# A change to a kernel

A Trainium2 kernel in Tile. Each change is traced through the code before it is run; then its result is given, and at the end why.

## The inputs

From the reference program:

~~~python
kernel_name = 'mk_sandwich_d1_jaxref_r8_e9f66d'
~~~

The reference program's inputs, by name, type and shape:

~~~text
L0_attn_x: float32 [1, 2048, 256]
L0_attn_wq_codes: float32 [256, 2048]
L0_attn_wq_scales: float32 [8, 2048]
L0_attn_bq: float32 [2048]
L0_attn_wk_codes: float32 [256, 2048]
L0_attn_wk_scales: float32 [8, 2048]
L0_attn_bk: float32 [2048]
L0_attn_wv_codes: float32 [256, 2048]
L0_attn_wv_scales: float32 [8, 2048]
L0_attn_bv: float32 [2048]
L0_attn_wo_codes: float32 [2048, 256]
L0_attn_wo_scales: float32 [64, 256]
L0_attn_bo: float32 [256]
L0_ffn_Wr: float32 [256, 8]
L0_ffn_Wg: float32 [8, 256, 176]
L0_ffn_Wu: float32 [8, 256, 176]
L0_ffn_Wd: float32 [8, 176, 256]
~~~

## The kernel

This version passes the check below.

~~~python
from contextlib import ExitStack
import concourse.bass as bass
import concourse.tile as tile
from concourse import bass_isa, mybir
from concourse.masks import make_identity
from concourse._compat import with_exitstack
F32 = mybir.dt.float32
F32R = mybir.dt.float32r
BF = mybir.dt.bfloat16
HP = mybir.dt.float16
I32 = mybir.dt.int32
U32 = mybir.dt.uint32
AF = mybir.ActivationFunctionType
ALU = mybir.AluOpType
AX = mybir.AxisListType
PSUM = bass.MemoryType.PSUM
DRAM = bass.MemoryType.DRAM
S = 2048
D = 256
NH = 16
F = NH * 128
NT = S // 128
E = 8
I = 176
EI = E * I
NCH = EI // 128
EPS = 1e-5
ISQ = 1.0 / 128.0 ** 0.5
XS = 1024.0
PS = 16384.0
@with_exitstack
def sandwich(
    ctx: ExitStack,
    tc: tile.TileContext,
    x: bass.AP,
    wq_codes: bass.AP,
    wq_scales: bass.AP,
    bq: bass.AP,
    wk_codes: bass.AP,
    wk_scales: bass.AP,
    bk: bass.AP,
    wv_codes: bass.AP,
    wv_scales: bass.AP,
    bv: bass.AP,
    wo_codes: bass.AP,
    wo_scales: bass.AP,
    bo: bass.AP,
    wr: bass.AP,
    wg: bass.AP,
    wu: bass.AP,
    wd: bass.AP,
    sel: bass.AP,
    out: bass.AP,
):
    nc = tc.nc
    const = ctx.enter_context(tc.tile_pool(name="const", bufs=1))
    dram = ctx.enter_context(tc.tile_pool(name="dram", bufs=1, space=DRAM))
    ot_d = [dram.tile([128, NH, 2, 512], HP, name=f"ot_d{b}") for b in range(4)]
    nhalf = const.tile([128, 4], F32)
    nc.gpsimd.memset(nhalf, -0.5)
    bqT = const.tile([128, NH], F32)
    bkT = const.tile([128, NH], F32)
    sig = const.tile([128, 4], F32)
    def rstd_of(mv, n, pool):
        v = pool.tile([128, n], F32, name="ln_v")
        nc.vector.tensor_scalar(v, mv[:, :, 1], EPS, None, ALU.add)
        r = pool.tile([128, n], F32, name="ln_r")
        nc.gpsimd.tensor_tensor(r, v, nhalf[:, :n], ALU.pow)
        return r
    small = ctx.enter_context(tc.tile_pool(name="small", bufs=4))
    attn_ctx = ExitStack()
    xpool = attn_ctx.enter_context(tc.tile_pool(name="xT", bufs=1))
    xnT = xpool.tile([128, NT, 4, 128], HP)
    wpool = attn_ctx.enter_context(tc.tile_pool(name="w", bufs=2))
    stage = attn_ctx.enter_context(tc.tile_pool(name="stage", bufs=1))
    def load_w(g, which, stage):
        codes, scales = {
            "q": (wq_codes, wq_scales),
            "k": (wk_codes, wk_scales),
            "v": (wv_codes, wv_scales),
        }[which]
        cols = bass.ts(g, 512)
        sc = stage.tile([128, 2, 512], F32, name="st_s")
        sv = scales.rearrange("(kc b) n -> b kc n", b=4)
        for b in range(4):
            nc.gpsimd.dma_start(
                out=sc[32 * b : 32 * b + 32],
                in_=sv[b : b + 1, :, cols].to_broadcast([32, 2, 512]),
            )
        cd = stage.tile([128, 2, 512], F32, name="st_c")
        nc.gpsimd.dma_start(
            out=cd, in_=codes.rearrange("(kc p) n -> p kc n", p=128)[:, :, cols]
        )
        if which == "v":
            nc.gpsimd.tensor_scalar(sc, sc, sig[:, 1:2], 1.0, ALU.mult, ALU.mult)
        else:
            nc.gpsimd.tensor_scalar(sc, sc, 1.0 / XS, 1.0, ALU.mult, ALU.mult)
        w = wpool.tile([128, 2, 512], BF, name="w" + which)
        nc.gpsimd.tensor_tensor(w, cd, sc, ALU.mult)
        return w
    W = {}
    def get_w(g, pool):
        if g < NH // 4 and g not in W:
            W[g] = {w: load_w(g, w, pool) for w in ("k", "q", "v")}
    psS = attn_ctx.enter_context(tc.tile_pool(name="psS", bufs=3, space=PSUM))
    psA = attn_ctx.enter_context(tc.tile_pool(name="psA", bufs=1, space=PSUM))
    kqv = attn_ctx.enter_context(tc.tile_pool(name="kqv", bufs=2))
    soft = attn_ctx.enter_context(tc.tile_pool(name="soft", bufs=2))
    with tc.tile_pool(name="start", bufs=2) as st:
        smax = st.tile([128, 128], F32, bufs=1)
        nc.scalar.dma_start(
            out=smax, in_=wv_scales.rearrange("b (c n) -> (b c) n", n=128)
        )
        xv = x.rearrange("b (c t p) d -> p (b c) t d", p=128, t=4)
        xts = []
        for c in range(4):
            xt = st.tile([128, 4, D], F32, name="xt")
            nc.sync.dma_start(out=xt, in_=xv[:, c])
            xts.append(xt)
            if c == 0:
                nc.scalar.dma_start(out=bqT, in_=bq.rearrange("(h p) -> p h", p=128))
                nc.scalar.dma_start(out=bkT, in_=bk.rearrange("(h p) -> p h", p=128))
                sm = st.tile([128, 4], F32, bufs=1)
                nc.vector.tensor_reduce(sm[:, 0:1], smax, AX.X, ALU.max)
                nc.vector.tensor_scalar(sm[:, 1:2], sm[:, 0:1], 1e-30, None, ALU.max)
                nc.gpsimd.partition_all_reduce(
                    sm[:, 2:3], sm[:, 1:2], 128, bass_isa.ReduceOp.max
                )
                nc.vector.tensor_scalar(
                    sm.bitcast(I32)[:, 3:4],
                    sm.bitcast(I32)[:, 2:3],
                    0x7F800000,
                    None,
                    ALU.bitwise_and,
                )
                nc.vector.tensor_scalar(
                    sig[:, 2:3], sm[:, 3:4], 0.125, None, ALU.mult
                )
                nc.vector.reciprocal(sig[:, 0:1], sig[:, 2:3])
                nc.vector.tensor_scalar(
                    sig[:, 1:2], sig[:, 0:1], 1.0 / XS, None, ALU.mult
                )
            mv = st.tile([128, 4, 2], F32, name="mv")
            for t in range(4):
                bs = st.tile([128, 6], F32, name="bs", bufs=4)
                nc.vector.bn_stats(bs, xt[:, t, :])
                nc.vector.bn_aggr(mv[:, t, :], bs)
            r = rstd_of(mv, 4, st)
            r2 = st.tile([128, 4], F32, name="r2")
            nc.vector.tensor_scalar(r2, r, XS, None, ALU.mult)
            xn = st.tile([128, 4, D], F32, name="xn")
            for t in range(4):
                nc.vector.tensor_scalar(
                    xn[:, t, :], xt[:, t, :], mv[:, t, 0:1], r2[:, t : t + 1],
                    ALU.subtract, ALU.mult,
                )
            xhl = st.tile([128, 4, 2, D], HP, name="xhl")
            nc.scalar.copy(xhl[:, :, 0, :], xn)
            nc.vector.tensor_tensor(xhl[:, :, 1, :], xn, xhl[:, :, 0, :], ALU.subtract)
            nc.sync.dma_start_transpose(
                out=xnT[:, 4 * c : 4 * c + 4].rearrange("p t j q -> p (t j) q"),
                in_=xhl.rearrange("p t l d -> p (t l d)"),
            )
        get_w(0, st)
    pt = attn_ctx.enter_context(tc.tile_pool(name="pt", bufs=2))
    K = {}
    Q = {}
    V = {}
    def proj_qk(which, h, b):
        w = W[h // 4][which]
        bias = (bqT if which == "q" else bkT)[:, h : h + 1]
        ps = psA.tile([128, 512], F32, name="pj")
        col = bass.ts(h % 4, 128)
        n = 0
        for kc in range(2):
            for hl in range(2):
                nc.tensor.matmul(
                    ps, w[:, kc, col], xnT[:, 4 * b : 4 * b + 4, hl * 2 + kc, :],
                    start=(n == 0), stop=(n == 3),
                )
                n += 1
        t = kqv.tile([128, 2, 512], F32R, name=which + "T", bufs=8 if which == "k" else 2)
        nc.scalar.activation(t[:, 0, :], ps, AF.Identity, bias=bias)
        nc.vector.scalar_tensor_tensor(
            t[:, 1, :], ps, bias, t[:, 0, :].bitcast(F32), ALU.add, ALU.subtract
        )
        (Q if which == "q" else K)[(h, b)] = t
    def proj_v(p, t0, n):
        w = W[p // 2]["v"]
        col = bass.ts(p % 2, 256)
        ps = psA.tile([128, 512], F32, name="pj")
        for j in range(n):
            i = 0
            for kc in range(2):
                for hl in range(2):
                    nc.tensor.matmul(
                        ps[:, bass.ts(j, 256)], xnT[:, t0 + j, hl * 2 + kc, :],
                        w[:, kc, col], start=(i == 0), stop=(i == 3),
                    )
                    i += 1
        if t0 % 4 == 0:
            V[(p, t0 // 4)] = kqv.tile([128, 2, 4, 256], HP, name="v", bufs=7)
        v = V[(p, t0 // 4)]
        sl = slice(t0 % 4, t0 % 4 + n)
        psv = ps[:, : n * 256].rearrange("p (t d) -> p t d", d=256)
        nc.scalar.copy(v[:, 0, sl, :], psv)
        nc.vector.tensor_tensor(v[:, 1, sl, :], psv, v[:, 0, sl, :], ALU.subtract)
    PT = {}
    def scores_half(h, t, half, m):
        q = Q[(h, t // 4)]
        qc = bass.ts(t % 4, 128)
        s = psS.tile([128, 2, 512], F32, name="s")
        for j in range(2):
            k = K[(h, 2 * half + j)]
            nc.tensor.matmul(s[:, j, :], q[:, 0, qc], k[:, 0, :], start=True, stop=False)
            nc.tensor.matmul(s[:, j, :], q[:, 0, qc], k[:, 1, :], start=False, stop=False)
        for j in range(2):
            k = K[(h, 2 * half + j)]
            nc.tensor.matmul(s[:, j, :], q[:, 1, qc], k[:, 0, :], start=False, stop=True)
        nc.vector.tensor_reduce(
            m[:, half : half + 1], s.rearrange("p a b -> p (a b)"), AX.X, ALU.max
        )
        return s
    def negmax(m):
        nc.vector.tensor_scalar(
            m[:, 2:3], m[:, 0:1], m[:, 1:2], -ISQ, ALU.max, ALU.mult
        )
    def softmax(h, t, ss, m):
        p = soft.tile([128, S], F32, name="p")
        for half in range(2):
            nc.scalar.activation(
                p[:, bass.ts(half, 1024)], ss[half].rearrange("p a b -> p (a b)"),
                AF.Exp, bias=m[:, 2:3], scale=ISQ, accum_out=m[:, 3 + half : 4 + half],
            )
        return p
    def high_part(h, t, m, p):
        nc.vector.tensor_scalar(
            m[:, 5:6], m[:, 3:4], m[:, 4:5], 1.0 / PS, ALU.add, ALU.mult
        )
        nc.vector.reciprocal(m[:, 6:7], m[:, 5:6])
        hl = soft.tile([128, 2, S], HP, name="hl")
        nc.scalar.activation(hl[:, 0, :], p, AF.Copy, scale=m[:, 6:7])
        if t % 4 == 0:
            PT[(h, t // 4)] = pt.tile([128, 4, 32, 128], HP, name="pt")
        nc.sync.dma_start_transpose(
            out=PT[(h, t // 4)][:, t % 4, 0:16, :], in_=hl[:, 0, :]
        )
        return hl
    def low_part(h, t, m, p, hl, half):
        c = bass.ts(half, 1024)
        nc.vector.scalar_tensor_tensor(
            hl[:, 1, c], p[:, c], m[:, 6:7], hl[:, 0, c], ALU.mult, ALU.subtract
        )
        if half == 1:
            nc.sync.dma_start_transpose(
                out=PT[(h, t // 4)][:, t % 4, 16:32, :], in_=hl[:, 1, :]
            )
    pvps = {}
    def pv_part(h, b, c0, c1):
        d = PT[(h, b)]
        if c0 == 0:
            pvps[(h, b)] = psA.tile([128, 512], F32, name="pv")
        ps = pvps[(h, b)]
        dc = bass.ts(h % 2, 128)
        for c in range(c0, c1):
            v = V[(h // 2, c // 4)]
            vh, vl = v[:, 0, c % 4, dc], v[:, 1, c % 4, dc]
            nc.tensor.matmul(ps, vh, d[:, :, c, :], start=(c == 0), stop=False)
            nc.tensor.matmul(ps, vh, d[:, :, 16 + c, :], start=False, stop=False)
            nc.tensor.matmul(ps, vl, d[:, :, c, :], start=False, stop=(c == 15))
        if c1 == 16:
            o = soft.tile([128, 2, 512], HP, name="o")
            nc.scalar.activation(o[:, 0, :], ps, AF.Copy, scale=1.0 / PS)
            nc.vector.scalar_tensor_tensor(
                o[:, 1, :], ps, 1.0 / PS, o[:, 0, :], ALU.mult, ALU.subtract
            )
            nc.gpsimd.dma_start(out=ot_d[b][:, h], in_=o)
    proj_qk("q", 0, 0)
    for b in range(4):
        proj_qk("k", 0, b)
    for u in range(2):
        proj_v(0, 2 * u, 2)
    FILL = {0: ("q", 0, 1), 2: ("k", 1, 0), 4: ("q", 0, 2), 6: ("k", 1, 1),
            8: ("q", 0, 3), 10: ("k", 1, 2), 12: ("q", 1, 0), 14: ("k", 1, 3)}
    LAG = 6
    NS = NH * NT
    prev = None
    for g in range(NS + LAG + 4):
        h, t = divmod(g, NT)
        pvb, pvq = divmod(g - LAG, 4)
        pvh, pvb = divmod(pvb, 4)
        do_pv = 0 <= g - LAG < NS
        ss = []
        if g < NS:
            m = small.tile([128, 8], F32, name="m")
            for half in range(2):
                ss.append(scores_half(h, t, half, m))
        if do_pv:
            pv_part(pvh, pvb, 4 * pvq, 4 * pvq + 4)
        if g < NS:
            negmax(m)
        if prev is not None:
            low_part(*prev, 0)
        if g < NS:
            p = softmax(h, t, ss, m)
            if t in FILL:
                kind, dh, b = FILL[t]
                if h + dh < NH:
                    proj_qk(kind, h + dh, b)
            if h == 0 and t < 6:
                proj_v(0, 4 + 2 * t, 2)
            elif h % 2 == 0 and t in (3, 5, 7, 8) and h > 0:
                proj_v(h // 2, 12 + (3, 5, 7, 8).index(t), 1)
            elif h % 2 == 0 and t in (9, 11, 13, 15) and h + 2 < NH:
                proj_v(h // 2 + 1, (t - 9) // 2, 1)
            elif h % 2 == 1 and t % 2 == 1 and h + 1 < NH:
                proj_v((h + 1) // 2, 4 + t // 2, 1)
        cur = None
        if g < NS:
            cur = (h, t, m, p, high_part(h, t, m, p))
        if prev is not None:
            low_part(*prev, 1)
        prev = cur
        if g < NS:
            if t == 8 and h % 4 == 0:
                get_w(h // 4 + 1, stage)
    attn_ctx.close()
    tw = ctx.enter_context(tc.tile_pool(name="tw", bufs=1))
    ident = tw.tile([128, 128], F32)
    make_identity(nc, ident)
    ident_h = tw.tile([128, 128], HP)
    nc.vector.tensor_copy(ident_h, ident)
    iota8 = tw.tile([128, 8], F32)
    nc.gpsimd.iota(iota8, [[1, 8]], base=0, channel_multiplier=0,
                   allow_small_or_imprecise_dtypes=True)
    crow = tw.tile([128, D], F32)
    wo = tw.tile([128, NH, D], BF)
    gw = tw.tile([128, 2, 2, EI], F32R)
    uw = tw.tile([128, 2, 2, EI], F32R)
    dw = tw.tile([128, 2, NCH, D], F32R)
    rw = tw.tile([128, 2, 2, E], F32R)
    selt = tw.tile([16, EI], HP)
    x1 = tw.tile([128, NT, D], F32)
    nc.scalar.dma_start(out=selt, in_=sel)
    p_gu = ctx.enter_context(tc.tile_pool(name="p_gu", bufs=2, space=PSUM))
    p_c = ctx.enter_context(tc.tile_pool(name="p_c", bufs=1, space=PSUM))
    p_d = ctx.enter_context(tc.tile_pool(name="p_d", bufs=1, space=PSUM))
    p_t = ctx.enter_context(tc.tile_pool(name="p_t", bufs=1, space=PSUM))
    with tc.tile_pool(name="tw0", bufs=1) as t0:
        scb = t0.tile([128, NH, D], F32)
        cdo = t0.tile([128, NH, D], F32)
        so = wo_scales.rearrange("(h b) n -> b h n", b=4)
        for b in range(4):
            nc.scalar.dma_start(
                out=scb[32 * b : 32 * b + 32],
                in_=so[b : b + 1].to_broadcast([32, NH, D]),
            )
        nc.sync.dma_start(out=cdo, in_=wo_codes.rearrange("(h p) n -> p h n", p=128))
        for hh in range(4):
            sl = slice(4 * hh, 4 * hh + 4)
            nc.vector.tensor_tensor(wo[:, sl], cdo[:, sl], scb[:, sl], ALU.mult)
        bvT = t0.tile([128, NH], F32)
        nc.scalar.dma_start(out=bvT, in_=bv.rearrange("(h p) -> p h", p=128))
        bob = t0.tile([128, D], F32)
        nc.scalar.dma_start(out=bob, in_=bo.partition_broadcast(128))
        bv3 = t0.tile([128, NH, 3], BF)
        res = t0.tile([128, 2, NH], F32)
        nc.vector.tensor_copy(bv3[:, :, 0], bvT)
        nc.vector.tensor_tensor(res[:, 0], bvT, bv3[:, :, 0], ALU.subtract)
        nc.vector.tensor_copy(bv3[:, :, 1], res[:, 0])
        nc.vector.tensor_tensor(res[:, 1], res[:, 0], bv3[:, :, 1], ALU.subtract)
        nc.vector.tensor_copy(bv3[:, :, 2], res[:, 1])
        pb = p_t.tile([128, 512], F32, name="tp")
        for h in range(NH):
            nc.tensor.matmul(
                pb[:3, :D], bv3[:, h, :], wo[:, h, :], start=(h == 0), stop=(h == NH - 1)
            )
        b3 = t0.tile([3, D], F32)
        nc.vector.tensor_copy(b3, pb[:3, :D])
        one3 = t0.tile([3, 128], F32)
        nc.gpsimd.memset(one3, 1.0)
        pb2 = p_t.tile([128, 512], F32, name="tp")
        nc.tensor.matmul(pb2[:, :D], one3, b3, start=True, stop=True)
        nc.vector.tensor_tensor(crow, pb2[:, :D], bob, ALU.add)
    with tc.tile_pool(name="tw1", bufs=1) as t1:
        for src, dst in ((wg, gw), (wu, uw)):
            stg = t1.tile([128, 2, EI], F32, name="stg")
            for kc in range(2):
                nc.scalar.dma_start(
                    out=stg[:, kc].rearrange("p (e i) -> p e i", e=E),
                    in_=src.rearrange("e (kc p) i -> kc p e i", p=128)[kc],
                )
                nc.scalar.copy(dst[:, 0, kc], stg[:, kc])
                nc.vector.tensor_tensor(
                    dst[:, 1, kc], stg[:, kc], dst[:, 0, kc].bitcast(F32), ALU.subtract
                )
        stg = t1.tile([128, NCH, D], F32, name="stg")
        nc.scalar.dma_start(
            out=stg, in_=wd.rearrange("e i d -> (e i) d").rearrange("(c p) d -> p c d", p=128)
        )
        nc.scalar.copy(dw[:, 0], stg)
        nc.vector.tensor_tensor(dw[:, 1], stg, dw[:, 0].bitcast(F32), ALU.subtract)
        rst = t1.tile([128, 2, E], F32)
        nc.scalar.dma_start(out=rst, in_=wr.rearrange("(kc p) e -> p kc e", p=128))
        nc.vector.tensor_copy(rw[:, 0], rst)
        nc.vector.tensor_tensor(rw[:, 1], rst, rw[:, 0].bitcast(F32), ALU.subtract)
    tp = ctx.enter_context(tc.tile_pool(name="tp", bufs=2))
    hpool = ctx.enter_context(tc.tile_pool(name="hp", bufs=3))
    XT = {}
    CT = {}
    def out_proj(b):
        oin = []
        for j in range(4):
            oi = tp.tile([128, 4, 2, 512], HP, name="oi", bufs=4)
            nc.sync.dma_start(out=oi, in_=ot_d[b][:, 4 * j : 4 * j + 4])
            oin.append(oi)
        xt = tp.tile([128, 4, D], F32, name="xt")
        nc.sync.dma_start(
            out=xt, in_=x.rearrange("b (c t p) d -> p (b c) t d", p=128, t=4)[:, b]
        )
        at = tp.tile([128, 4, D], F32, name="at", bufs=1)
        mv = tp.tile([128, 4, 2], F32, name="mv")
        for t in range(4):
            ps = p_t.tile([128, 512], F32, name="tp")
            n = 0
            for h in range(NH):
                for hl in range(2):
                    nc.tensor.matmul(
                        ps[:, :D], oin[h // 4][:, h % 4, hl, bass.ts(t, 128)], wo[:, h, :],
                        start=(n == 0), stop=(n == 2 * NH - 1),
                    )
                    n += 1
            nc.vector.scalar_tensor_tensor(
                at[:, t, :], ps[:, :D], sig[:, 2:3], crow, ALU.mult, ALU.add
            )
            bs = tp.tile([128, 6], F32, name="bs", bufs=4)
            nc.vector.bn_stats(bs, at[:, t, :])
            nc.vector.bn_aggr(mv[:, t, :], bs)
        r = rstd_of(mv, 4, tp)
        mv2 = tp.tile([128, 4, 2], F32, name="mv2")
        for t in range(4):
            x1t = x1[:, 4 * b + t, :]
            nc.vector.tensor_scalar(
                at[:, t, :], at[:, t, :], mv[:, t, 0:1], r[:, t : t + 1],
                ALU.subtract, ALU.mult,
            )
            nc.vector.tensor_tensor(x1t, at[:, t, :], xt[:, t, :], ALU.add)
            bs = tp.tile([128, 6], F32, name="bs", bufs=4)
            nc.vector.bn_stats(bs, x1t)
            nc.vector.bn_aggr(mv2[:, t, :], bs)
        r2 = rstd_of(mv2, 4, tp)
        xn = tp.tile([128, 4, D], F32, name="xn2", bufs=1)
        xT = tp.tile([128, 2, 2, 512], F32R, name="xT")
        for t in range(4):
            nc.vector.tensor_scalar(
                xn[:, t, :], x1[:, 4 * b + t, :], mv2[:, t, 0:1], r2[:, t : t + 1],
                ALU.subtract, ALU.mult,
            )
        for kc in range(2):
            ps = p_t.tile([128, 512], F32, name="tp")
            for t in range(4):
                nc.tensor.transpose(ps[:, bass.ts(t, 128)], xn[:, t, bass.ts(kc, 128)], ident)
            nc.scalar.copy(xT[:, 0, kc], ps)
            nc.vector.tensor_tensor(
                xT[:, 1, kc], ps, xT[:, 0, kc].bitcast(F32), ALU.subtract
            )
        XT[b] = xT
        ps = p_t.tile([128, 512], F32, name="tp")
        for t in range(4):
            n = 0
            tc_ = bass.ts(t, 128)
            for kc in range(2):
                for a, w in ((0, 0), (0, 1), (1, 0)):
                    nc.tensor.matmul(
                        ps[:, 8 * t : 8 * t + 8], xT[:, a, kc, tc_], rw[:, w, kc, :],
                        start=(n == 0), stop=(n == 5),
                    )
                    n += 1
        lg = tp.tile([128, 4, 8], F32, name="lg")
        nc.vector.tensor_copy(lg, ps[:, :32].rearrange("p (t e) -> p t e", e=8))
        mx = tp.tile([128, 4, 8], F32, name="mx")
        ix = tp.tile([128, 4, 8], U32, name="ix")
        for t in range(4):
            nc.vector.max(mx[:, t, :], lg[:, t, :])
            nc.vector.max_index(ix[:, t, :], mx[:, t, :], lg[:, t, :])
        ixf = tp.tile([128, 4, 2], F32, name="ixf")
        nc.vector.tensor_copy(ixf, ix[:, :, 0:2])
        w12 = tp.tile([128, 4, 2], F32, name="w12")
        d12 = tp.tile([128, 4, 2], F32, name="d12")
        nc.vector.tensor_tensor(d12[:, :, 0], mx[:, :, 0], mx[:, :, 1], ALU.subtract)
        nc.vector.tensor_tensor(d12[:, :, 1], mx[:, :, 1], mx[:, :, 0], ALU.subtract)
        nc.scalar.activation(w12, d12, AF.Sigmoid)
        cw = tp.tile([128, 4, 2, 8], F32, name="cw")
        chl = tp.tile([128, 4, 16], HP, name="chl")
        for t in range(4):
            for j in range(2):
                nc.vector.tensor_scalar(
                    cw[:, t, j, :], iota8, ixf[:, t, j : j + 1], w12[:, t, j : j + 1],
                    ALU.is_equal, ALU.mult,
                )
        c32 = tp.tile([128, 4, 8], F32, name="c32")
        nc.vector.tensor_tensor(c32, cw[:, :, 0, :], cw[:, :, 1, :], ALU.add)
        nc.vector.tensor_scalar(c32, c32, 4096.0, None, ALU.mult)
        nc.vector.tensor_copy(chl[:, :, 0:8], c32)
        nc.vector.tensor_tensor(chl[:, :, 8:16], c32, chl[:, :, 0:8], ALU.subtract)
        pc = p_t.tile([16, 512], HP, name="tp")
        for t in range(4):
            nc.tensor.transpose(pc[:, bass.ts(t, 128)], chl[:, t, :], ident_h)
        cT = tp.tile([16, 512], HP, name="cT")
        nc.vector.tensor_copy(cT, pc)
        CT[b] = cT
    def ffn(b, mid):
        xT, cT = XT[b], CT[b]
        dps = p_d.tile([128, 4, D], F32, name="dps")
        hs = {}
        def down(c):
            hh = hs.pop(c)
            for t in range(4):
                tc_ = bass.ts(t, 128)
                nc.tensor.matmul(dps[:, t, :], hh[:, 0, tc_], dw[:, 0, c], start=(c == 0 and t % 2 == 0), stop=False)
                nc.tensor.matmul(dps[:, t, :], hh[:, 0, tc_], dw[:, 1, c], start=False, stop=False)
                nc.tensor.matmul(dps[:, t, :], hh[:, 1, tc_], dw[:, 0, c], start=False, stop=(c == NCH - 1 and t % 2 == 1))
        for c in range(NCH):
            cs = bass.ts(c, 128)
            pss = []
            for nm, w in (("g", gw), ("u", uw)):
                ps = p_gu.tile([128, 512], F32, name=nm)
                n = 0
                for kc in range(2):
                    for a, wl in ((0, 0), (1, 0), (0, 1)):
                        nc.tensor.matmul(
                            ps, w[:, wl, kc, cs], xT[:, a, kc, :],
                            start=(n == 0), stop=(n == 5),
                        )
                        n += 1
                pss.append(ps)
            pc = p_c.tile([128, 512], F32, name="c")
            nc.tensor.matmul(pc, selt[:, cs], cT, start=True, stop=True)
            sg = hpool.tile([128, 512], F32, name="sg")
            nc.scalar.activation(sg, pss[0], AF.Sigmoid)
            cu = hpool.tile([128, 512], F32, name="cu")
            nc.scalar.copy(cu, pc)
            nc.vector.tensor_tensor(sg, sg, pss[0], ALU.mult)
            nc.vector.tensor_tensor(cu, cu, pss[1], ALU.mult)
            nc.vector.tensor_tensor(sg, sg, cu, ALU.mult)
            hh = hpool.tile([128, 2, 512], F32R, name="hh")
            nc.scalar.copy(hh[:, 0], sg)
            nc.vector.tensor_tensor(hh[:, 1], sg, hh[:, 0].bitcast(F32), ALU.subtract)
            hs[c] = hh
            if c == 4 and mid is not None:
                mid()
            if c >= 2:
                down(c - 2)
        down(NCH - 2)
        down(NCH - 1)
        y = tp.tile([128, 4, D], F32, name="y")
        nc.scalar.copy(y, dps)
        mv = tp.tile([128, 4, 2], F32, name="mv")
        for t in range(4):
            bs = tp.tile([128, 6], F32, name="bs", bufs=4)
            nc.vector.bn_stats(bs, y[:, t, :])
            nc.vector.bn_aggr(mv[:, t, :], bs)
        r = rstd_of(mv, 4, tp)
        for t in range(4):
            nc.vector.tensor_scalar(
                y[:, t, :], y[:, t, :], mv[:, t, 0:1], r[:, t : t + 1],
                ALU.subtract, ALU.mult,
            )
        nc.vector.tensor_tensor(y, y, x1[:, 4 * b : 4 * b + 4, :], ALU.add)
        nc.sync.dma_start(
            out=out.rearrange("b (c t p) d -> p (b c) t d", p=128, t=4)[:, b], in_=y
        )
    out_proj(0)
    out_proj(1)
    for b in range(4):
        ffn(b, (lambda b=b: out_proj(b + 2)) if b < 2 else None)
_INS = [
    "L0_attn_x", "L0_attn_wq_codes", "L0_attn_wq_scales", "L0_attn_bq",
    "L0_attn_wk_codes", "L0_attn_wk_scales", "L0_attn_bk",
    "L0_attn_wv_codes", "L0_attn_wv_scales", "L0_attn_bv",
    "L0_attn_wo_codes", "L0_attn_wo_scales", "L0_attn_bo",
    "L0_ffn_Wr", "L0_ffn_Wg", "L0_ffn_Wu", "L0_ffn_Wd",
]
def kernel(**inputs):
    import numpy as np
    import concourse.bacc as bacc
    from concourse.bass_utils import run_bass_kernel_spmd
    nc = bacc.Bacc("TRN2", target_bir_lowering=False, num_devices=1)
    arrays, args = {}, []
    def add(name, a):
        a = np.ascontiguousarray(a)
        arrays[name] = a
        args.append(
            nc.dram_tensor(name, a.shape, mybir.dt.from_np(a.dtype), kind="ExternalInput").ap()
        )
    for name in _INS:
        add(f"in_{name}", inputs[name])
    sel = np.zeros((16, EI), np.float16)
    for e in range(E):
        sel[e, e * I : (e + 1) * I] = 2.0 ** -12
        sel[8 + e, e * I : (e + 1) * I] = 2.0 ** -12
    add("const_sel", sel)
    args.append(nc.dram_tensor("out_0", (1, S, D), F32, kind="ExternalOutput").ap())
    with tile.TileContext(nc) as tc:
        sandwich(tc, *args)
    r = run_bass_kernel_spmd(nc, [arrays], core_ids=[0])
    return r.results[0]["out_0"]
~~~

## The check

Each version is built for the chip and then run in the instruction-level simulator with its race detector on. The run must end, and the outputs must be finite and agree with the reference within bounds. A version can fail by a data race, a semaphore race, a deadlock, NaN or inf, wrong values, a read of memory that it has not written, or a refusal by the build. The simulator fills memory that was never written with NaN and refuses most reads of bytes that still belong to an earlier tile. Tile gives a tile its slot at its first write; tiles of one tag take their slots in the order in which the code first writes them, while other ready work may be reordered; a deadlock over slots is found when the kernel is built.

## Change 1, to the kernel above

~~~diff
--- before.py
+++ after.py
@@ -411,7 +411,7 @@
     def out_proj(b):
         oin = []
         for j in range(4):
-            oi = tp.tile([128, 4, 2, 512], HP, name="oi", bufs=4)
+            oi = tp.tile([128, 4, 2, 512], HP, name="oi", bufs=3)
             nc.sync.dma_start(out=oi, in_=ot_d[b][:, 4 * j : 4 * j + 4])
             oin.append(oi)
         xt = tp.tile([128, 4, D], F32, name="xt")
@@ -450,7 +450,7 @@
             nc.vector.bn_aggr(mv2[:, t, :], bs)
         r2 = rstd_of(mv2, 4, tp)
         xn = tp.tile([128, 4, D], F32, name="xn2", bufs=1)
-        xT = tp.tile([128, 2, 2, 512], F32R, name="xT")
+        xT = tp.tile([128, 2, 2, 512], F32R, name="xT", bufs=3)
         for t in range(4):
             nc.vector.tensor_scalar(
                 xn[:, t, :], x1[:, 4 * b + t, :], mv2[:, t, 0:1], r2[:, t : t + 1],
@@ -602,6 +602,7 @@
     add("const_sel", sel)
     args.append(nc.dram_tensor("out_0", (1, S, D), F32, kind="ExternalOutput").ap())
     with tile.TileContext(nc) as tc:
-        sandwich(tc, *args)
+        with tc.manual_schedule():
+            sandwich(tc, *args)
     r = run_bass_kernel_spmd(nc, [arrays], core_ids=[0])
     return r.results[0]["out_0"]
~~~

### Trace

1. The hunks, in order.
   - `oi`, pool `tp`: `bufs=4` becomes `bufs=3`. Each tile is 4\*2\*512 fp16 = 8192 bytes per partition.
   - `xT`, pool `tp`: the pool's 2 becomes `bufs=3`. Each tile is 2\*2\*512 F32R = 8192 bytes per partition.
   - The call `sandwich(tc, *args)` is now inside `with tc.manual_schedule():`. No buffer is named, but the scheduling of every instruction is concerned.

2. Space. `oi` goes from 32768 to 24576 bytes and `xT` from 16384 to 24576 bytes. The net change in pool `tp` is 0 bytes, so space is not at issue. Shapes and dtypes are unchanged, and so is operand legality.

3. The `oi` ring, writers. In `out_proj(0)`, `for j in range(4)` first writes oi0 into slot 0, oi1 into slot 1 and oi2 into slot 2. The DMA for j=3 is the first write of oi3, and no fourth slot exists. It needs one of oi0, oi1 or oi2 released, and a release depends on all accessors of that tile. The question is whether all the readers of any of these three can finish without oi3.

4. The `oi` ring, readers. The matmul reads `oin[h // 4][:, h % 4, hl, bass.ts(t, 128)]` inside `for t in range(4)`, then h from 0 to 15, then hl.
   - At t=0, h=0..3 reads oi0, h=4..7 reads oi1, h=8..11 reads oi2 and h=12..15 reads oi3.
   - At t=1, t=2 and t=3 the same four tiles are read again.
   - The last read of oi0 is therefore t=3, h=3, hl=1. For oi1 it is t=3, h=7, and for oi2 it is t=3, h=11.

   In code order, the t=0 matmul with n=24 already needs oi3, before any tile's last reader.

5. Could reordering save it, by running the t=1..3 reads of oi0 before t=0 finishes? Each t opens `ps = p_t.tile([128, 512], F32, name="tp")`, and `p_t` has `bufs=1`. The t=1 tile needs the t=0 tile released, and that follows `scalar_tensor_tensor(at[:, t, :], ps[:, :D], ...)`. That instruction needs the stop matmul at n=31, which reads oi3. Tiles of one tag are first written in code order, so t=3 cannot get the bank earlier.

   The cycle is: oi3's DMA waits for the release of oi0 (or oi1 or oi2); the release waits for the t=3 matmuls; those wait for the single `tp` bank through t=2, t=1 and t=0; and t=0 waits for oi3. No order of issue breaks it, whatever the scheduling mode.

6. `xT` under the second hunk. `out_proj(0)` and `out_proj(1)` fill slots 0 and 1, and `ffn(0)` calls `mid()` at c=4, which runs `out_proj(2)` and writes XT[2]. XT[0] is still read by the gate and up matmuls at c=5..10, because NCH = 1408/128 = 11. With 3 slots XT[2] goes to slot 2 with no wait. In `ffn(1)`, XT[3] takes slot 0 after `ffn(0)` has ended. This hunk holds.

7. `cT` lives just as long. It keeps the pool's 2 slots. CT[2], written in `out_proj(2)` at c=4 of `ffn(0)`, needs CT[0] released, yet `nc.tensor.matmul(pc, selt[:, cs], cT, ...)` reads CT[0] at c=5..10, later in the code. If Vector keeps code order, that is a second unmet wait. Similarly `pt` has 2 slots: the third tile is first written in `high_part` at g=8, while PT[(0, 0)] is last read by `pv_part` at g=9 (LAG = 6, g-LAG = 3, c0=12). Whether either of these blocks depends on what `manual_schedule` fixes. Both would be waits on slots, the same kind of failure as in step 5.

8. `tc.manual_schedule()` itself. Its definition is not among the printed lines. If it keeps code order, it only removes freedom to reorder, and the cycle in step 5 already holds with full freedom. Nothing printed shows that it drops semaphores, so no race is claimed from it.

9. Weighing. The `oi` cycle is certain on every schedule: four tiles live together on three slots, and the single-bank `tp` tag forces t=0 to finish first. The `cT` and `pt` waits are possible and would end the same way. The remaining doubt is whether the builder refuses the new context manager outright. The forecast is a slot deadlock found while the kernel is built.

Verdict before the run: it deadlocks (chance of passing: 3 in 100).

### Result

The version deadlocked.

~~~text
DeadlockException: Deadlock detected!
Tile oi_13292 (needed by I-13293, InstDMACopy from kernel.py::415) is waiting for a slot of tag 'oi' (without tag= or offset=, a tile's tag is its name) of pool 'tp' (bufs=3); all of that tag's slots are held by oi_13286, oi_13288, oi_13290.
If the tiles on a line above must be live at the same time, raise bufs= for their tag or give some of them another tag.
  line 604, in kernel: with tile.TileContext(nc) as tc:
~~~

## Trying a fix

Steps 3 to 5 found it: `oi_13292` is the fourth live tile, and `oi_13286`, `oi_13288` and `oi_13290` hold all slots of `bufs=3`. Four slots are needed, so that line returns. Step 7's `cT` has the same slip and gets three slots, matching `xT`.

~~~diff
--- before.py
+++ after.py
@@ -412,5 +412,5 @@
         oin = []
         for j in range(4):
-            oi = tp.tile([128, 4, 2, 512], HP, name="oi", bufs=3)
+            oi = tp.tile([128, 4, 2, 512], HP, name="oi", bufs=4)
             nc.sync.dma_start(out=oi, in_=ot_d[b][:, 4 * j : 4 * j + 4])
             oin.append(oi)
@@ -507,5 +507,5 @@
         for t in range(4):
             nc.tensor.transpose(pc[:, bass.ts(t, 128)], chl[:, t, :], ident_h)
-        cT = tp.tile([16, 512], HP, name="cT")
+        cT = tp.tile([16, 512], HP, name="cT", bufs=3)
         nc.vector.tensor_copy(cT, pc)
         CT[b] = cT
~~~

Four `oi` slots let all of t=0 run. Three `cT` slots let CT[2] be written while CT[0] is read through c=10, even if Vector keeps code order. The tail's SBUF tiles total about 209184 bytes per partition, under about 212,800 but close. The `pt` wait of step 7 apparently passed, since the run reached `oi`. A further wait hidden under `manual_schedule` remains the main risk. Chance of passing: 82 in 100.

The patched version passed the check.

The pass confirms that four `oi` slots suffice and that `manual_schedule` and three `xT` slots are accepted; it ran in the simulator, not on a chip. The patch cures the fault for the check. It gives up the smaller `oi` ring, so pool `tp` grows by 9216 bytes over the first kernel. "Step 7's `cT` has the same slip" is not proven, because four `oi` slots with two `cT` slots were not run under `manual_schedule`.

## Why change 1 failed

A tile takes its slot at its first write, and the slot returns only after all accesses of its tile. A tag therefore needs at least as many slots as it has tiles that must all be written before the last read of any one of them can be reached; for `oi` that is four, and the change left three. The rule comes from the language, and the message shows it applied. Before the change, the fourth slot protected these lines.

On a chip. The build stops while the instructions are being ordered, so no program exists and nothing reaches a chip.

The trace in hindsight. Steps 3 to 5 decided it. Step 9 is false for one of its two extra waits: "The `cT` and `pt` waits are possible and would end the same way". The patched version keeps `manual_schedule` and the two `pt` slots, and it passes, so the `pt` wait ends. Step 7 put the `pt` wait only as a condition, and the pass answers it: that wait does not block. The pass also settles the doubt whether the builder refuses `manual_schedule`. The `cT` suspicion stays unsettled, because the patched version gives that tag a third slot and two were not run with four `oi` slots under `manual_schedule`. Steps 7 and 8 left the unprinted behaviour of `manual_schedule` open.

To carry over. When `bufs` of a tag is lowered, count the tiles of that tag that must be written before any of them can have its last read, and check whether a single-slot PSUM tag keeps the later reads from moving ahead. A tile that those reads do not need may wait for its slot, as the third `pt` tile does.
